# A change to a kernel

A Trainium2 kernel in raw Bass. Each change is traced through the code before it is run; then its result is given, and at the end why.

## The inputs

From the reference program:

~~~python
kernel_name = 'mk_conv_preact_d2_conv_nchw32_21909f'
_drawn_inputs = setup_inputs
def setup_inputs(seed: int = 0):
    np.random.seed(seed)
    _w = jnp.asarray
    def _rec_inputs():
        import jax
        import jax.numpy as jnp
        _gk = jax.random.key(seed)
        x = -0.000125 + 0.9999 * jax.random.normal(jax.random.fold_in(_gk, 1), (16, 32, 256, 256), jnp.float32)
        return x
    x = _rec_inputs()
    def _L0_conv_setup():
        import jax, jax.numpy as jnp
        import numpy as np
        MODES1 = 16
        MODES2 = 16
        key = jax.random.key(seed)
        k1, k2, k3 = jax.random.split(key, 3)
        B, Cin, Cout, H, W = (16, 32, 32, 256, 256)
        scale = (1.0 / (Cin * Cout)) ** 0.5
        x = jax.random.normal(k1, (B, Cin, H, W), dtype=jnp.float32)
        w_real = jax.random.normal(k2, (Cin, Cout, MODES1, MODES2), dtype=jnp.float32) * scale
        w_imag = jax.random.normal(k3, (Cin, Cout, MODES1, MODES2), dtype=jnp.float32) * scale
        return {'x': x, 'w_real': w_real, 'w_imag': w_imag}
    _L0_conv_all = _L0_conv_setup()
    _L0_conv_in = {k: v for k, v in _L0_conv_all.items() if k in ('w_real', 'w_imag', )}
    del _L0_conv_all
    def _L1_conv_setup():
        import jax, jax.numpy as jnp
        import numpy as np
        key = jax.random.key(seed)
        k1, k2, k3 = jax.random.split(key, 3)
        x = jax.random.normal(k1, (8, 32, 128, 128), dtype=jnp.float32)
        weight = jax.random.normal(k2, (32, 32, 3, 3), dtype=jnp.float32)
        bias = jax.random.normal(k3, (32,), dtype=jnp.float32)
        return {'x': x, 'weight': weight, 'bias': bias, 'stride': 1, 'padding': 1}
    _L1_conv_all = _L1_conv_setup()
    _L1_conv_in = {k: v for k, v in _L1_conv_all.items() if k in ('weight', 'bias', )}
    del _L1_conv_all
    return {
        "x": x,
        "L0_conv_w_real": _L0_conv_in["w_real"],
        "L0_conv_w_imag": _L0_conv_in["w_imag"],
        "L1_conv_weight": _L1_conv_in["weight"],
        "L1_conv_bias": _L1_conv_in["bias"],
    }
def setup_inputs(seed=0):
    import zlib
    import numpy as np
    out = dict(_drawn_inputs(seed))
    spreads = {}
    factors = {'L0_conv_w_real': 8.0, 'L0_conv_w_imag': 8.0, 'L1_conv_weight': 4.816}
    for name, (base, spread) in spreads.items():
        noise = np.random.default_rng([zlib.crc32(name.encode()), seed]).standard_normal(out[name].shape)
        drawn = base * np.exp(spread * noise) if base else spread * noise
        out[name] = jnp.asarray(drawn.astype(out[name].dtype))
    for name, factor in factors.items():
        out[name] = (out[name] * factor).astype(out[name].dtype)
    return out
~~~

## The kernel

This version passes the check below. Parts that the changes do not touch are left out, as marked.

~~~python
import concourse.bass as bass
from concourse import mybir
from contextlib import ExitStack
B, C, H, W = 16, 32, 256, 256
N = H * W
M = 16
P = 128
EPS = 1e-5
K3 = 3
FFT = 512
CUT = (FFT - H) // 2
OUTW = H + K3 - 1 - CUT
NBLK = 33
COL0 = W - 4 * NBLK
TAPW = 4 + K3 - 1
X_UP = 4096.0
W_UP = 1024.0
O_DOWN = 2.0 ** -13
T_DOWN = 2.0 ** -4
E_UP = 1024.0
G_UP = 64.0
K_UP = 1024.0
def bass_spectral_then_conv(nc: bass.Bass, x, w_real, w_imag, conv_w, conv_b,
                            cf_d, l_d, cst_d, e_d, ident_d, rep_d, m2_d, mg_d, dw_d, sel_d, out, samples=B):
    f32, f16 = mybir.dt.float32, mybir.dt.float16
    ALU, ACT, AX = mybir.AluOpType, mybir.ActivationFunctionType, mybir.AxisListType
    ctx = ExitStack()
    with ctx:
        def sb(name, shape, dt):
            return ctx.enter_context(nc.sbuf_tensor(name, shape, dt))
        def sem(name):
            return ctx.enter_context(nc.semaphore(name))
        img = [sb(f"img{k}", [P, 2, C, W], f32) for k in range(2)]
# ... lines 34 to 38 left out
        prod_oo = shared[0:32, 512:1024]
        ospec = shared[0:32, 1024:1536]
        prod_ox = shared[0:32, 1536:2048]
# ... lines 42 to 48 left out
        opair = sb("opair", [P, 2, 4, M, 2], f32)
        ostat = sb("ostat", [P, C, 32], f16)
        half = sb("half", [P, 3, 512], f32)
        edge = sb("edge", [P, 2, 9 * P], f32)
        edgeT = sb("edgeT", [2 * NBLK, P], f32)
        gn = sb("gn", [P, 2, NBLK, OUTW], f16)
        prod_sum = sb("prod_sum", [32, 2, C], f32)
        junk = sb("junk", [P, C], f32)
        edge_out = sb("edge_out", [NBLK, 2, P], f32)
        wconv = sb("wconv", [P, 2, K3, TAPW * C], f16)
        bias_rows = sb("bias_rows", [P, C], f32)
# ... lines 60 to 64 left out
        ident = sb("ident", [P, P], f32)
# ... lines 66 to 68 left out
        mask_g = sb("mask_g", [P, C], f32)
        dw_is = sb("dw_is", [P, 4], f32)
        sel = sb("sel", [32, 2 * P], f32)
        nu = sb("nu", [P, 12], f32)
        sc = sb("sc", [P, 32], f32)
        bank = [ctx.enter_context(nc.psum_tensor(f"bank{k}", [P, 512], f32)) for k in range(8)]
        MAXES, NU0, RNU0, NU1, RNU1, ALPHA, BETA, NUV, NUV2, NUM, BIAS_CD = range(11)
        MU, MS, MUSQ, VAR, VE, RS, XS, DC, DOX, DOO, U0, SIG, A0, A1, A2, GS, GB, ROOT, ROOT2 = range(19)
        def col(t, k, n=1):
            return t[:, k:k + n]
# ... lines 79 to 91 left out
        loaded = [[sem(f"loaded{k}{q}") for q in range(4)] for k in range(2)]
# ... lines 93 to 100 left out
        var1_ready = sem("var1_ready")
        dev1_ready = sem("dev1_ready")
# ... lines 103 to 114 left out
        prods_ready = sem("prods_ready")
        s2_mm = sem("s2_mm")
        s2_read = sem("s2_read")
# ... lines 118 to 120 left out
        t_lo = sem("t_lo")
        s_mm = sem("s_mm")
        x1_up = sem("x1_up")
        s_copied = sem("s_copied")
        x1_low = sem("x1_low")
        edge_packed = sem("edge_packed")
        edge_moved = sem("edge_moved")
        packed = sem("packed")
        corner_mm = sem("corner_mm")
        z_ready = sem("z_ready")
# ... lines 131 to 139 left out
        conv_added = sem("conv_added")
        stored = [[sem(f"stored{t}{q}") for q in range(4)] for t in range(2)]
        act_step = sem("act_step")
        dve_step = sem("dve_step")
        dve_setup = sem("dve_setup")
        pe_setup = sem("pe_setup")
        PIECES = [(u, j) for u in range(9) for j in range(4 * u, min(4 * u + 5, NBLK))]
        SLOTS = [7, 4, 4] + [2, 2, 1] * 5 + [1]
        S2_SLOT = 6
        assert sum(SLOTS) == len(PIECES) == 41
        def pieces_in(slot):
            return PIECES[sum(SLOTS[:slot]):sum(SLOTS[:slot + 1])]
        def banks_ending_in(slot):
            return [u for u, j in pieces_in(slot) if j == min(4 * u + 4, NBLK - 1)]
        def conv_ps(u):
            return bank[4 + (u + (u >= 5)) % 2]
        EDGE_J = [(0, 8), (8, 16), (16, 24), (24, NBLK)]
        CORNER = [(4 * k, min(4 * k + 4, NBLK)) for k in range(9)]
        QS = (3, 2, 1, 0)
        xr = x.rearrange("b (q c) (t p) w -> b t q p c w", q=4, t=2)
        outr = out.rearrange("b (q c) (t p) w -> b t q p c w", q=4, t=2)
        LAST = samples - 1
        PAIRS = (samples - 2) // 2
        def over_samples(eng, step):
            step(0, 0, 0)
            if PAIRS:
                with eng.Fori(0, PAIRS) as p:
                    step(2 * p + 1, p, 1)
                    step(2 * p + 2, p + 1, 0)
            step(LAST, LAST // 2, 1)
        def corner(v, part):
            if v < 9:
                j0, j1 = CORNER[v]
                w = P * (j1 - j0)
                return half[:, v % 3, 0:w], w, gn[:, part, j0:j1, 2:OUTW]
            return half[:, v % 3, 0:2 * NBLK], 2 * NBLK, gn[:, part, :, 0:2]
        def corner_in(z, v):
            return z.rearrange("p (j h) -> p j h", h=P) if v < 9 else z.rearrange("p (r j) -> p j r", r=2)
        block = ctx.enter_context(nc.Block())
        @block.sync
        def _(sp):
            for dst, src in ((cf, cf_d), (lt, l_d), (cst, cst_d), (et, e_d), (ident, ident_d), (rep, rep_d),
                             (mask2, m2_d), (mask_g, mg_d), (dw_is, dw_d), (sel, sel_d)):
                sp.dma_start(dst[:], src).then_inc(tables_in, 16)
            sp.dma_start(shared[0:C, 0:288].rearrange("c (o k) -> c o k", k=9),
                         conv_w.rearrange("o c a b -> c o (a b)")).then_inc(weights_in, 16)
            sp.dma_start(nu[0:C, BIAS_CD:BIAS_CD + 1], conv_b.rearrange("(c a) -> c a", a=1)).then_inc(weights_in, 16)
            for s in range(4):
                for ri, w in enumerate((w_real, w_imag)):
                    sp.dma_start(img[1][32 * s:32 * s + 32, ri].rearrange("p c w -> p (c w)"),
                                 w.rearrange("i o m n -> i (o m n)")).then_inc(weights_in, 16)
            for q in QS:
                for t in range(2):
                    sp.dma_start(img[0][:, t, 8 * q:8 * q + 8, :], xr[0, t, q]).then_inc(loaded[0][q], 16)
            sp.wait_ge(weights_done, 2)
            for q in QS:
                for t in range(2):
                    sp.dma_start(img[1][:, t, 8 * q:8 * q + 8, :], xr[1, t, q]).then_inc(loaded[1][q], 16)
            def turn_over(n, k, load):
                def send(t, first=0):
                    for q in QS:
                        sp.dma_start(outr[n - 1, t, q, first:P], img[1 - k][first:P, t, 8 * q:8 * q + 8, :])\
                            .then_inc(stored[t][q], 16)
                def fetch(t, *qs):
                    for q in qs:
                        sp.dma_start(img[1 - k][:, t, 8 * q:8 * q + 8, :], xr[n + 1, t, q]).then_inc(loaded[1 - k][q], 16)
                sp.wait_ge(x1_low, 16 * n)
                send(1, OUTW - CUT)
                sp.wait_ge(edge_done, n)
                sp.dma_start(out[n - 1, :, CUT:OUTW, :].rearrange("c h w -> h c w"), img[1 - k][0:OUTW - CUT, 1])\
                    .then_inc(edge_stored, 16)
                if load:
                    for q in QS:
                        sp.wait_ge(stored[1][q], 16 * n)
                    sp.wait_ge(edge_stored, 16 * n)
                    fetch(1, *QS)
                sp.wait_ge(conv_added, 9 * n)
                send(0)
                if load:
                    for qs in ((3,), (2,), (1, 0)):
                        for q in qs:
                            sp.wait_ge(stored[0][q], 16 * n)
                        fetch(0, *qs)
            if PAIRS:
                with sp.Fori(2, PAIRS + 2) as p:
                    turn_over(2 * p - 3, 1, True)
                    turn_over(2 * p - 2, 0, True)
            turn_over(LAST, 1, False)
            turn_over(samples, 0, False)
            for t in range(2):
                for q in range(4):
                    sp.wait_ge(stored[t][q], 16 * samples)
            sp.wait_ge(edge_stored, 16 * samples)
        @block.tensor
        def _(pe):
# ... lines 235 to 245 left out
            def conv_edge(n):
                pe.wait_ge(g_lo, 10 * n + 10)
                for i in range(2):
                    pairs = [(OUTW - 1, 1), (OUTW - 2, 2)] if i == 0 else [(OUTW - 1, 2)]
                    terms = [(r, a, gh, wh) for r, a in pairs for gh, wh in ((0, 0), (0, 1), (1, 0))]
                    for k, (r, a, gh, wh) in enumerate(terms):
                        nc.tensor.matmul(bank[6][0:NBLK, i * P:i * P + 64], gn[:, gh, :, r],
                                         wconv[:, wh, a, 4 * C:6 * C], start=(k == 0), stop=False, skip_group_check=True)
                        last = nc.tensor.matmul(bank[6][0:NBLK - 1, i * P:i * P + P], gn[:, gh, 1:NBLK, r],
                                                wconv[:, wh, a, 0:4 * C], start=False, stop=(k == len(terms) - 1),
                                                skip_group_check=True)
                last.then_inc(edge_mm, 1)
            def conv_piece(n, u, j):
                if u == 0 and j == 0:
                    pe.wait_ge(g_lo, 10 * n + 10)
                if j == 4 * u and u >= 2:
                    pe.wait_ge(conv_added, 9 * n + (u - 1 if u < 5 or u > 6 else 5))
                lo = 0 if j > 4 * u else 4
                hi = TAPW if j < 4 * u + 4 else 4
                at = (j - 1 - 4 * u + (1 if lo else 0)) * P
                jobs = [(a, gh, wh) for gh, wh in ((0, 0), (0, 1), (1, 0)) for a in range(K3)]
                ends = j == min(4 * u + 4, NBLK - 1)
                for k, (a, gh, wh) in enumerate(jobs):
                    last = nc.tensor.matmul(conv_ps(u)[:, at:at + (hi - lo) * C], gn[:, gh, j, 2 - a:2 - a + P],
                                            wconv[:, wh, a, lo * C:hi * C], start=(j == 4 * u and k == 0),
                                            stop=(ends and k == len(jobs) - 1), skip_group_check=True)
                if ends:
                    last.then_inc(conv_mm, 1)
            def corner_turn(n, v):
                if v >= 2:
                    pe.wait_ge(z_ready, 10 * n + v - 1)
                if v < 9:
                    pe.wait_ge(packed, 9 * n + v + 1)
                    for j in range(CORNER[v][1] - CORNER[v][0]):
                        last = nc.tensor.transpose(bank[6 + v % 2][:, P * j:P * j + P],
                                                   half[:, v % 3, P * j:P * j + P], ident[:, :])
                else:
                    pe.wait_ge(edge_moved, 64 * n + 64)
                    last = nc.tensor.transpose(bank[6 + v % 2][:, 0:2 * NBLK], edgeT[:, :], ident[0:2 * NBLK, 0:2 * NBLK])
                last.then_inc(corner_mm, 1)
            def conv_slot(n, slot):
                for u, j in pieces_in(slot):
                    if (u, j) == (6, 24):
                        pe.wait_ge(s2_read, n + 2)
                    conv_piece(n, u, j)
            def step(n, use, k):
                prev = n - 1
                has_prev = not isinstance(n, int) or n > 0
                if has_prev:
                    pe.wait_ge(x1_up, 16 * n)
                    pe.wait_ge(s_copied, 16 * n)
                for i, q in enumerate(QS):
                    pe.wait_ge(loaded[k][q], 32 * (use + 1))
                    if i > 0 or has_prev:
                        pe.wait_ge(cols_sb, 4 * n + i)
# ... lines 301 to 304 left out
                                img[k][:, t, 8 * q + j:8 * q + j + 5:4, :], start=(t == 0), stop=(t == 1))
                    last.then_inc(cols_mm, 1)
                    if has_prev:
                        corner_turn(prev, 2 * i)
                    pe.wait_ge(cols_sb, 4 * n + i + 1)
                    if i > 0 or has_prev:
                        pe.wait_ge(turn_sb, 4 * n + i)
# ... lines 312 to 314 left out
                                                       colsum[:, i % 2, e * W + h * P:e * W + h * P + P], ident[:, :])
                    last.then_inc(turn_mm, 1)
                    if has_prev:
                        corner_turn(prev, 2 * i + 1)
                pe.wait_ge(moments_ready, n + 1)
                nc.tensor.matmul(bank[2][:, 0:P], ones[:, :], moments[:, :, :, :], start=True, stop=True).then_inc(sums_mm, 1)
                if has_prev:
                    corner_turn(prev, 8)
                pe.wait_ge(turn_sb, 4 * n + 4)
                for g in range(4):
                    for k4 in range(4):
# ... lines 326 to 328 left out
                                                lt[:, k4, :], start=(k4 == 0), stop=(k4 == 3))
                last.then_inc(spec_mm, 1)
                if has_prev:
                    corner_turn(prev, 9)
                    conv_edge(prev)
                    conv_slot(prev, 0)
                pe.wait_ge(xdiag_ready, 4 * n + 4)
# ... lines 336 to 357 left out
                def over_w(r):
                    if r == 1:
                        pe.wait_ge(ospec_ready, n + 1)
                    for o in range(2):
                        for c in range(4):
                            last = nc.tensor.matmul(bank[r % 2][32 * c:32 * c + 32, o * W:o * W + W],
                                                    ostat[:, 2 * r + o, :], cst[:, :], start=True, stop=True)
                    last.then_inc(t_mm, 1)
# ... lines 366 to 390 left out
            over_samples(pe, step)
            pe.wait_ge(x1_up, 16 * samples)
            pe.wait_ge(s_copied, 16 * samples)
            for v in range(10):
                corner_turn(LAST, v)
            conv_edge(LAST)
            pe.wait_ge(conv_added, 9 * LAST)
            for u, j in PIECES:
                conv_piece(LAST, u, j)
        @block.scalar
        def _(act):
            def edge_out_copy(n):
                act.wait_ge(edge_mm, n + 1)
                src = bank[6][:, 0:2 * P].rearrange("p (i f) -> p i f", i=2)
                nc.scalar.activation(edge_out[0:32, :, :], src[0:32], ACT.Copy, scale=nu[0:32, BETA:BETA + 1])
                nc.scalar.activation(edge_out[32:33, :, 0:64], src[32:33, :, 0:64], ACT.Copy,
                                     scale=nu[32:33, BETA:BETA + 1]).then_inc(edge_sb, 1)
                act.wait_ge(edge_sb, n + 1)
            def edge_out_send(n, first):
                for q in (first, first + 1):
                    j0, j1 = EDGE_J[q]
                    if q >= 2:
                        act.wait_ge(edge_added, 3 * n + q - 1)
                    for i in range(2):
                        act.dma_start(edge[i:i + 1, q % 2, 0:P * (j1 - j0)].rearrange("p (j f) -> p j f", f=P),
                                      edge_out[j0:j1, i, :]).then_inc(edge_back[q % 2], 16)
# ... lines 417 to 423 left out
            def pack(n, k, v):
                if v == 0:
                    act.wait_ge(x1_low, 16 * n + 16)
                if v >= 3:
                    act.wait_ge(g_lo, 10 * n + v - 2)
                j0, j1 = CORNER[v]
                src = img[k][:, 1, :, COL0 + 4 * j0:COL0 + 4 * j1].rearrange("p c w -> p w c")
                nc.scalar.activation(half[:, v % 3, 0:P * (j1 - j0)].rearrange("p (w c) -> p w c", c=C), src, ACT.Copy)\
                    .then_inc(packed, 1)
# ... lines 433 to 443 left out
            def step(n, use, k):
# ... lines 445 to 490 left out
                pairs = opair[:, :, :, :, :].rearrange("p r s n e -> p r (s n) e")
                nc.scalar.activation(pairs[:, 0, :, 0], pairs[:, 1, :, 1], ACT.Copy).then_inc(act_step, 1)
                nc.scalar.activation(pairs[:, 0, :, 1], pairs[:, 1, :, 0], ACT.Copy, scale=-1.0).then_inc(act_step, 1)
                act.wait_ge(act_step, 6 * n + 6)
                src = opair[:, :, :, :, :].rearrange("p r s n e -> p (r s) (n e)").unsqueeze(2).broadcast_to([P, 8, 4, 32])
                nc.scalar.activation(obroad, src, ACT.Copy).then_inc(obroad_ready, 1)
                if has_prev:
                    edge_out_send(n - 1, 2)
                act.wait_ge(oturn_mm, n + 1)
                for ri in range(2):
                    dst = ostat[:, :, :].rearrange("p o (g r s) -> p r s g o", g=4, r=2)[:, ri]
                    nc.scalar.activation(dst, bank[ri][:, :].rearrange("p (s g o) -> p s g o", s=4, g=4),
                                         ACT.Copy, scale=O_DOWN).then_inc(ostat_hi, 1)
                nc.scalar.activation(ospec, bank[1][0:32, :], ACT.Copy).then_inc(ospec_ready, 1)
                def rows_hi(r):
                    act.wait_ge(t_mm, 16 * n + r + 1)
                    nc.scalar.activation(trow[r % 2], bank[r % 2][:, :], ACT.Copy, scale=T_DOWN).then_inc(t_hi, 1)
                rows_hi(0)
                for r in range(16):
# ... lines 510 to 513 left out
                        act.wait_ge(x1_low, 16 * n + r - 1)
                    nc.scalar.activation(half[:, r % 2, :], bank[3 + 4 * (r % 2)][:, :], ACT.Copy,
                                         scale=col(nu, ALPHA)).then_inc(s_copied, 1)
                    if r == 8:
                        act.wait_ge(var1_ready, n + 1)
                        nc.scalar.activation(col(sc, ROOT), col(sc, A0), ACT.Sqrt).then_inc(dev1_ready, 1)
                    if r in (9, 15):
                        q = r // 12
                        act.wait_ge(x1_up, 16 * n + 8 * q + 8)
                        if q > 0:
                            act.wait_ge(edge_moved, 64 * n + 32)
                        elif has_prev:
                            act.wait_ge(edge_moved, 64 * n)
                        dst = edge[96:P, :, :].rearrange("p a b -> p (a b)")[:, 0:NBLK * 64]\
                            .rearrange("p (j c) -> p j c", c=16)
                        src = img[k][96:P, 0, 16 * q:16 * q + 16, COL0:W].rearrange("p c w -> p w c")
                        nc.scalar.activation(dst, src, ACT.Copy).then_inc(edge_packed, 1)
                        act.wait_ge(edge_packed, 2 * n + q + 1)
                        if q == 0 and has_prev:
                            act.wait_ge(corner_mm, 10 * n)
                        for i in range(2):
                            act.dma_start(
                                edgeT[NBLK * i:NBLK * i + NBLK, :].rearrange("p (d c) -> p d c", d=4)[:, :, 16 * q:16 * q + 16],
                                edge[P - 2 + i:P - 1 + i, :, :].rearrange("p a b -> p (a b)")[:, 0:NBLK * 64]
                                .rearrange("p (j d c) -> p j d c", d=4, c=16)).then_inc(edge_moved, 16)
                if has_prev:
                    act.wait_ge(edge_done, n)
            over_samples(act, step)
# ... lines 542 to 551 left out
        def _(pool):
            nc.gpsimd.memset(xdiag[:, :, :, :], 0.0).then_inc(cleared, 1)
            nc.gpsimd.memset(edge_out[:, :, :], 0.0).then_inc(cleared, 1)
            nc.gpsimd.memset(bias_rows[:, :], 0.0).then_inc(cleared, 1)
            pool.wait_ge(cleared, 3)
            for c in range(4):
                pool.dma_start(bias_rows[32 * c:32 * c + 1, :], conv_b.rearrange("(a c) -> a c", a=1)).then_inc(bias_in, 16)
            def edge_add(n, k):
                for q, (j0, j1) in enumerate(EDGE_J):
                    w0, w1 = 4 * j0, min(4 * j1, OUTW)
                    pool.wait_ge(edge_back[q % 2], 64 * n + 32 * (q // 2) + 32)
                    rows = img[k][0:2, 1, :, w0:w1]
                    src = edge[0:2, q % 2, 0:C * (w1 - w0)].rearrange("p (w o) -> p o w", o=C)
                    nc.gpsimd.tensor_tensor(rows, rows, src, ALU.add).then_inc(edge_added if q < 3 else edge_done, 1)
            def low_half(n, v):
                pool.wait_ge(g_hi, 10 * n + v + 1)
                z, w, hi = corner(v, 0)
                nc.gpsimd.tensor_tensor(corner(v, 1)[2], corner_in(z, v), hi, ALU.subtract).then_inc(g_lo, 1)
            def step(n, use, k):
                if not isinstance(n, int) or n > 0:
                    for v in range(10):
                        low_half(n - 1, v)
                    edge_add(n - 1, 1 - k)
                for r in range(16):
                    pool.wait_ge(s_copied, 16 * n + r + 1)
                    part = img[k][:, 1, 2 * r:2 * r + 2, :].rearrange("p c w -> p (c w)")
                    nc.gpsimd.tensor_tensor(part, part, half[:, r % 2, :], ALU.add).then_inc(x1_low, 1)
            over_samples(pool, step)
            for v in range(10):
                low_half(LAST, v)
            edge_add(LAST, 1)
        @block.vector
        def _(dve):
            nc.vector.memset(ones[:, :], 1.0).then_inc(ones_set, 1)
            count = [0]
            def link(ins):
                count[0] += 1
                ins.then_inc(dve_setup, 1)
                dve.wait_ge(dve_setup, count[0])
# ... lines 591 to 650 left out
            def conv_add(n, k, u):
                dve.wait_ge(conv_mm, 9 * n + u + 1)
                if u == 0:
                    dve.wait_ge(edge_packed, 2 * n + 2)
                w = min(16, OUTW - 16 * u)
                x1 = img[k][:, 0, :, 16 * u:16 * u + w]
                ps = conv_ps(u)[:, 0:w * C].rearrange("p (w o) -> p o w", o=C)
                nc.vector.scalar_tensor_tensor(x1, ps, col(nu, BETA), x1, ALU.mult, ALU.add).then_inc(conv_added, 1)
            def step(n, use, k):
                has_prev = not isinstance(n, int) or n > 0
                at = [0]
                def conv_adds(slot):
                    if has_prev:
                        for u in banks_ending_in(slot):
                            conv_add(n - 1, 1 - k, u)
                def then(ins):
                    at[0] += 1
                    ins.then_inc(dve_step, 1)
                    dve.wait_ge(dve_step, STEPS * n + at[0])
                def rsqrt(to, v, asked, root):
                    dve.wait_ge(asked, n + 1)
                    dve.wait_ge(root, n + 1)
                    then(nc.vector.reciprocal(col(sc, to), col(sc, ROOT)))
                    then(nc.vector.tensor_tensor(col(sc, ROOT2), col(sc, to), col(sc, to), ALU.mult))
                    then(nc.vector.tensor_tensor(col(sc, ROOT2), col(sc, ROOT2), col(sc, v), ALU.mult))
                    then(nc.vector.tensor_scalar(col(sc, ROOT2), col(sc, ROOT2), -0.5, 1.5, ALU.mult, ALU.add))
                    then(nc.vector.tensor_tensor(col(sc, to), col(sc, to), col(sc, ROOT2), ALU.mult))
# ... lines 678 to 729 left out
                    last = nc.vector.tensor_tensor(prod_ox[:, P * s:P * s + P].rearrange("p (g c) -> p g c", g=4), xt[:, s],
                                                   ospec[:, P * s:P * s + P].rearrange("p (g c) -> p g c", g=4), ALU.mult)
                last.then_inc(xt_read, 1)
                def s2_squares():
                    then(nc.vector.tensor_tensor(prod_oo, ospec, ospec, ALU.mult))
                    then(nc.vector.tensor_scalar(prod_oo[:, 0:C], prod_oo[:, 0:C], sel[:, P:P + 1], None, ALU.mult))
                def s2_over_modes():
                    dve.wait_ge(xt_read, n + 1)
                    for i, prod in enumerate((prod_ox, prod_oo)):
                        last = nc.vector.tensor_reduce(prod_sum[:, i, :], prod.rearrange("p (k c) -> p c k", c=C), AX.X, ALU.add)
                    last.then_inc(prods_ready, 1)
                def s2_by_group():
                    dve.wait_ge(s2_mm, n + 1)
                    for i, to in enumerate((DOX, DOO, U0)):
                        last = nc.vector.tensor_tensor_reduce(out=junk[:, :], in0=bank[5][:, C * i:C * i + C], in1=mask_g[:, :],
                                                              scale=1.0, scalar=0.0, op0=ALU.mult, op1=ALU.add,
                                                              accum_out=col(sc, to))
                        if i < 2:
                            then(last)
                    last.then_inc(s2_read, 1)
                def s2_scalars():
                    dve.wait_ge(s2_read, n + 1)
                    ve, rs, var0 = (col(sc, a) for a in (VE, RS, VAR))
                    then(nc.vector.tensor_tensor(col(sc, SIG), ve, rs, ALU.mult))
                    then(nc.vector.tensor_tensor(col(sc, A0), col(sc, SIG), col(sc, DOX), ALU.mult))
                    then(nc.vector.scalar_tensor_tensor(col(sc, A0), col(sc, A0), col(nu, NUV), var0, ALU.mult, ALU.add))
                    then(nc.vector.tensor_tensor(col(sc, A1), col(sc, U0), col(sc, U0), ALU.mult))
                    then(nc.vector.tensor_tensor(col(sc, A1), col(sc, DOO), col(sc, A1), ALU.subtract))
                    then(nc.vector.scalar_tensor_tensor(col(sc, A0), col(sc, A1), col(nu, NUV2), col(sc, A0), ALU.mult, ALU.add))
                    nc.vector.tensor_scalar(col(sc, A0), col(sc, A0), 0.0, EPS, ALU.max, ALU.add).then_inc(var1_ready, 1)
                def s2_scalars_end():
                    rsqrt(A1, A0, var1_ready, dev1_ready)
                    then(nc.vector.tensor_scalar(col(sc, GS), col(sc, A1), G_UP, None, ALU.mult))
                    then(nc.vector.scalar_tensor_tensor(col(sc, A2), col(sc, U0), col(nu, NUM), col(sc, MU), ALU.mult, ALU.add))
                    then(nc.vector.tensor_tensor(col(sc, A2), col(sc, A2), col(nu, BIAS_CD), ALU.add))
                    nc.vector.scalar_tensor_tensor(col(sc, GB), col(sc, A2), -1.0, col(sc, GS), ALU.mult, ALU.mult)\
                        .then_inc(znorm_scalars, 1)
                def add_x(r):
                    dve.wait_ge(s_mm, 32 * n + 2 * r + 1)
                    part = img[k][:, 0, 2 * r:2 * r + 2, :].rearrange("p c w -> p (c w)")
                    nc.vector.scalar_tensor_tensor(part, bank[2 + 4 * (r % 2)][:, :], col(nu, ALPHA), part, ALU.mult, ALU.add)\
                        .then_inc(x1_up, 1)
                def rows_lo(r):
                    dve.wait_ge(t_hi, 16 * n + r + 1)
                    lo = trow[r % 2][64:P, :]
                    nc.vector.scalar_tensor_tensor(lo, bank[r % 2][64:P, :], T_DOWN, lo, ALU.mult, ALU.subtract).then_inc(t_lo, 1)
                rows_lo(0)
                beside = {0: s2_squares, 1: s2_over_modes, 4: s2_by_group, 6: s2_scalars, 9: s2_scalars_end}
                for r in range(16):
                    if r < 15:
                        rows_lo(r + 1)
                    add_x(r)
                    if r in beside:
                        beside[r]()
                    conv_adds(2 + r)
                conv_adds(18)
                assert at[0] == STEPS, at[0]
            STEPS = DVE_STEPS
            setup()
            over_samples(dve, step)
            for u in range(9):
                conv_add(LAST, 1, u)
O_SCALE_INV = 2.0 ** -15
DVE_STEPS = 34
def _tables():
    import numpy as np
    p = np.arange(P)
    m = np.arange(M)
    def halves(a):
        hi = a.astype(np.float16)
        return hi, (a - hi).astype(np.float16)
    h = np.arange(2)[None, :, None] * P + p[:, None, None]
    ang = 2 * np.pi * (h * m % H) / H
    cf = np.concatenate([np.cos(ang), np.sin(ang)], -1).astype(np.float32)
    ang = 2 * np.pi * (h * m % W) / W
    lt = np.zeros((P, 4, 96), np.float32)
    for half in range(2):
        c, s = np.cos(ang[:, half]), np.sin(ang[:, half])
        lt[:, half, 0:32:2], lt[:, half, 1:32:2] = -s, c
        lt[:, 2 + half, 0:32:2], lt[:, 2 + half, 1:32:2] = -c, -s
    w = np.arange(W)
    ang = 2 * np.pi * (m[:, None] * w % W) / W
    hi, lo = halves(np.stack([np.cos(ang), np.sin(ang)], 1).reshape(32, W))
    cst = np.concatenate([hi, lo, hi, lo], 0)
    g, r, s = np.meshgrid(np.arange(4), np.arange(2), np.arange(4), indexing="ij")
    mm = (4 * g + s).reshape(32, 1)
    rr = r.reshape(32, 1)
    hh = np.arange(H)
    ang = 2 * np.pi * (mm * hh % H) / H
    e = np.where(rr == 0, np.cos(ang), -np.sin(ang))
    e[4] = 1.0
    hi, lo = halves(e * E_UP)
    et = np.concatenate([hi, lo, hi, lo], 0).reshape(P, 2, P)
    c = np.arange(C)
    same = (p[:, None] % C) // 2 == c // 2
    mask2 = np.repeat(same[:, :, None] / 512.0, 2, 2).astype(np.float32)
    sel = np.zeros((32, 2 * P), np.float32)
    sel[1, :P] = 1
    sel[:, P] = 1
    sel[0, P], sel[1, P] = 0, 2
    return {"cf": cf, "lt": lt, "cst": cst, "et": et, "ident": np.eye(P, dtype=np.float32),
            "rep": (p % C == c[:, None]).astype(np.float32), "mask2": mask2,
            "mg": same.astype(np.float32), "dw": (p[:, None] // C == np.arange(4)).astype(np.float32), "sel": sel}
_INS = ["x", "L0_conv_w_real", "L0_conv_w_imag", "L1_conv_weight", "L1_conv_bias"]
def kernel(**inputs):
# ... lines 835 to 840 left out
    for name, a in [(n, inputs[n]) for n in _INS] + list(_tables().items()):
        a = _np.ascontiguousarray(a)
        arrays[f"in_{name}_dram"] = a
        args.append(nc.dram_tensor(f"in_{name}_dram", a.shape, _mybir.dt.from_np(a.dtype), kind="ExternalInput").ap())
    o = nc.dram_tensor("out_0_dram", (B, C, H, W), _mybir.dt.float32, kind="ExternalOutput").ap()
# ... lines 846 to 849 left out
~~~

## The check

Each version is built for the chip and then run in the instruction-level simulator with its race detector on. The run must end, and the outputs must be finite and agree with the reference within bounds. A version can fail by a data race, a semaphore race, a deadlock, NaN or inf, wrong values, a read of memory that it has not written, or a refusal by the build. The simulator fills memory that was never written with NaN and refuses most reads of bytes that still belong to an earlier tile.

## Change 1, to the kernel above

~~~diff
--- before.py
+++ after.py
@@ -49,11 +49,10 @@
         opair = sb("opair", [P, 2, 4, M, 2], f32)
         ostat = sb("ostat", [P, C, 32], f16)
         half = sb("half", [P, 3, 512], f32)
-        edge = sb("edge", [P, 2, 9 * P], f32)
-        edgeT = sb("edgeT", [2 * NBLK, P], f32)
+        edge = sb("edge", [2, 2, 9 * P], f32)
         gn = sb("gn", [P, 2, NBLK, OUTW], f16)
         prod_sum = sb("prod_sum", [32, 2, C], f32)
-        junk = sb("junk", [P, C], f32)
+        junk = sb("junk", [P, 3 * C], f32)
         edge_out = sb("edge_out", [NBLK, 2, P], f32)
         wconv = sb("wconv", [P, 2, K3, TAPW * C], f16)
         bias_rows = sb("bias_rows", [P, C], f32)
@@ -123,8 +122,6 @@
         x1_up = sem("x1_up")
         s_copied = sem("s_copied")
         x1_low = sem("x1_low")
-        edge_packed = sem("edge_packed")
-        edge_moved = sem("edge_moved")
         packed = sem("packed")
         corner_mm = sem("corner_mm")
         z_ready = sem("z_ready")
@@ -144,15 +141,16 @@
         dve_setup = sem("dve_setup")
         pe_setup = sem("pe_setup")
         PIECES = [(u, j) for u in range(9) for j in range(4 * u, min(4 * u + 5, NBLK))]
-        SLOTS = [7, 4, 4] + [2, 2, 1] * 5 + [1]
+        SLOTS = [7, 4, 4] + [3, 3, 2, 2] + [3] * 5 + [1] + [0] * 6
         S2_SLOT = 6
         assert sum(SLOTS) == len(PIECES) == 41
+        S2_WAIT, ROOT_WAIT, ROOT_STEP = 6, 4, 6
         def pieces_in(slot):
             return PIECES[sum(SLOTS[:slot]):sum(SLOTS[:slot + 1])]
         def banks_ending_in(slot):
             return [u for u, j in pieces_in(slot) if j == min(4 * u + 4, NBLK - 1)]
         def conv_ps(u):
-            return bank[4 + (u + (u >= 5)) % 2]
+            return bank[4 + u % 2]
         EDGE_J = [(0, 8), (8, 16), (16, 24), (24, NBLK)]
         CORNER = [(4 * k, min(4 * k + 4, NBLK)) for k in range(9)]
         QS = (3, 2, 1, 0)
@@ -174,7 +172,7 @@
                 return half[:, v % 3, 0:w], w, gn[:, part, j0:j1, 2:OUTW]
             return half[:, v % 3, 0:2 * NBLK], 2 * NBLK, gn[:, part, :, 0:2]
         def corner_in(z, v):
-            return z.rearrange("p (j h) -> p j h", h=P) if v < 9 else z.rearrange("p (r j) -> p j r", r=2)
+            return z.rearrange("p (j h) -> p j h", h=P) if v < 9 else z.rearrange("p (j r) -> p j r", r=2)
         block = ctx.enter_context(nc.Block())
         @block.sync
         def _(sp):
@@ -196,15 +194,14 @@
                 for t in range(2):
                     sp.dma_start(img[1][:, t, 8 * q:8 * q + 8, :], xr[1, t, q]).then_inc(loaded[1][q], 16)
             def turn_over(n, k, load):
-                def send(t, first=0):
-                    for q in QS:
-                        sp.dma_start(outr[n - 1, t, q, first:P], img[1 - k][first:P, t, 8 * q:8 * q + 8, :])\
-                            .then_inc(stored[t][q], 16)
-                def fetch(t, *qs):
-                    for q in qs:
-                        sp.dma_start(img[1 - k][:, t, 8 * q:8 * q + 8, :], xr[n + 1, t, q]).then_inc(loaded[1 - k][q], 16)
+                def send(t, q, first=0):
+                    sp.dma_start(outr[n - 1, t, q, first:P], img[1 - k][first:P, t, 8 * q:8 * q + 8, :])\
+                        .then_inc(stored[t][q], 16)
+                def fetch(t, q):
+                    sp.dma_start(img[1 - k][:, t, 8 * q:8 * q + 8, :], xr[n + 1, t, q]).then_inc(loaded[1 - k][q], 16)
                 sp.wait_ge(x1_low, 16 * n)
-                send(1, OUTW - CUT)
+                for q in QS:
+                    send(1, q, OUTW - CUT)
                 sp.wait_ge(edge_done, n)
                 sp.dma_start(out[n - 1, :, CUT:OUTW, :].rearrange("c h w -> h c w"), img[1 - k][0:OUTW - CUT, 1])\
                     .then_inc(edge_stored, 16)
@@ -212,14 +209,16 @@
                     for q in QS:
                         sp.wait_ge(stored[1][q], 16 * n)
                     sp.wait_ge(edge_stored, 16 * n)
-                    fetch(1, *QS)
+                    for q in QS:
+                        fetch(1, q)
                 sp.wait_ge(conv_added, 9 * n)
-                send(0)
-                if load:
-                    for qs in ((3,), (2,), (1, 0)):
-                        for q in qs:
-                            sp.wait_ge(stored[0][q], 16 * n)
-                        fetch(0, *qs)
+                send(0, QS[0])
+                for i, q in enumerate(QS):
+                    if i < 3:
+                        send(0, QS[i + 1])
+                    if load:
+                        sp.wait_ge(stored[0][q], 16 * n)
+                        fetch(0, q)
             if PAIRS:
                 with sp.Fori(2, PAIRS + 2) as p:
                     turn_over(2 * p - 3, 1, True)
@@ -259,7 +258,7 @@
                 if u == 0 and j == 0:
                     pe.wait_ge(g_lo, 10 * n + 10)
                 if j == 4 * u and u >= 2:
-                    pe.wait_ge(conv_added, 9 * n + (u - 1 if u < 5 or u > 6 else 5))
+                    pe.wait_ge(conv_added, 9 * n + u - 1)
                 lo = 0 if j > 4 * u else 4
                 hi = TAPW if j < 4 * u + 4 else 4
                 at = (j - 1 - 4 * u + (1 if lo else 0)) * P
@@ -271,29 +270,34 @@
                                             stop=(ends and k == len(jobs) - 1), skip_group_check=True)
                 if ends:
                     last.then_inc(conv_mm, 1)
-            def corner_turn(n, v):
+            def corner_turn(n, k, v):
                 if v >= 2:
                     pe.wait_ge(z_ready, 10 * n + v - 1)
+                if v == 0:
+                    pe.wait_ge(x1_up, 16 * n + 16)
+                    pe.wait_ge(s_copied, 16 * n + 16)
                 if v < 9:
                     pe.wait_ge(packed, 9 * n + v + 1)
                     for j in range(CORNER[v][1] - CORNER[v][0]):
                         last = nc.tensor.transpose(bank[6 + v % 2][:, P * j:P * j + P],
                                                    half[:, v % 3, P * j:P * j + P], ident[:, :])
                 else:
-                    pe.wait_ge(edge_moved, 64 * n + 64)
-                    last = nc.tensor.transpose(bank[6 + v % 2][:, 0:2 * NBLK], edgeT[:, :], ident[0:2 * NBLK, 0:2 * NBLK])
+                    for j in range(NBLK):
+                        for d in range(4):
+                            last = nc.tensor.matmul(bank[6 + v % 2][32 * d:32 * d + 32, 2 * j:2 * j + 2],
+                                                    img[k][96:P, 0, :, COL0 + 4 * j + d], ident[96:P, P - 2:P],
+                                                    start=True, stop=True)
                 last.then_inc(corner_mm, 1)
             def conv_slot(n, slot):
                 for u, j in pieces_in(slot):
-                    if (u, j) == (6, 24):
+                    if (u, j) == (5, 20):
                         pe.wait_ge(s2_read, n + 2)
                     conv_piece(n, u, j)
             def step(n, use, k):
                 prev = n - 1
                 has_prev = not isinstance(n, int) or n > 0
                 if has_prev:
-                    pe.wait_ge(x1_up, 16 * n)
-                    pe.wait_ge(s_copied, 16 * n)
+                    pe.wait_ge(t_lo, 16 * n)
                 for i, q in enumerate(QS):
                     pe.wait_ge(loaded[k][q], 32 * (use + 1))
                     if i > 0 or has_prev:
@@ -305,7 +309,7 @@
                                 img[k][:, t, 8 * q + j:8 * q + j + 5:4, :], start=(t == 0), stop=(t == 1))
                     last.then_inc(cols_mm, 1)
                     if has_prev:
-                        corner_turn(prev, 2 * i)
+                        corner_turn(prev, 1 - k, 2 * i)
                     pe.wait_ge(cols_sb, 4 * n + i + 1)
                     if i > 0 or has_prev:
                         pe.wait_ge(turn_sb, 4 * n + i)
@@ -315,11 +319,11 @@
                                                        colsum[:, i % 2, e * W + h * P:e * W + h * P + P], ident[:, :])
                     last.then_inc(turn_mm, 1)
                     if has_prev:
-                        corner_turn(prev, 2 * i + 1)
+                        corner_turn(prev, 1 - k, 2 * i + 1)
                 pe.wait_ge(moments_ready, n + 1)
                 nc.tensor.matmul(bank[2][:, 0:P], ones[:, :], moments[:, :, :, :], start=True, stop=True).then_inc(sums_mm, 1)
                 if has_prev:
-                    corner_turn(prev, 8)
+                    corner_turn(prev, 1 - k, 8)
                 pe.wait_ge(turn_sb, 4 * n + 4)
                 for g in range(4):
                     for k4 in range(4):
@@ -329,7 +333,7 @@
                                                 lt[:, k4, :], start=(k4 == 0), stop=(k4 == 3))
                 last.then_inc(spec_mm, 1)
                 if has_prev:
-                    corner_turn(prev, 9)
+                    corner_turn(prev, 1 - k, 9)
                     conv_edge(prev)
                     conv_slot(prev, 0)
                 pe.wait_ge(xdiag_ready, 4 * n + 4)
@@ -392,7 +396,7 @@
             pe.wait_ge(x1_up, 16 * samples)
             pe.wait_ge(s_copied, 16 * samples)
             for v in range(10):
-                corner_turn(LAST, v)
+                corner_turn(LAST, 1, v)
             conv_edge(LAST)
             pe.wait_ge(conv_added, 9 * LAST)
             for u, j in PIECES:
@@ -494,8 +498,6 @@
                 act.wait_ge(act_step, 6 * n + 6)
                 src = opair[:, :, :, :, :].rearrange("p r s n e -> p (r s) (n e)").unsqueeze(2).broadcast_to([P, 8, 4, 32])
                 nc.scalar.activation(obroad, src, ACT.Copy).then_inc(obroad_ready, 1)
-                if has_prev:
-                    edge_out_send(n - 1, 2)
                 act.wait_ge(oturn_mm, n + 1)
                 for ri in range(2):
                     dst = ostat[:, :, :].rearrange("p o (g r s) -> p r s g o", g=4, r=2)[:, ri]
@@ -514,28 +516,11 @@
                         act.wait_ge(x1_low, 16 * n + r - 1)
                     nc.scalar.activation(half[:, r % 2, :], bank[3 + 4 * (r % 2)][:, :], ACT.Copy,
                                          scale=col(nu, ALPHA)).then_inc(s_copied, 1)
-                    if r == 8:
+                    if r == ROOT_STEP:
                         act.wait_ge(var1_ready, n + 1)
                         nc.scalar.activation(col(sc, ROOT), col(sc, A0), ACT.Sqrt).then_inc(dev1_ready, 1)
-                    if r in (9, 15):
-                        q = r // 12
-                        act.wait_ge(x1_up, 16 * n + 8 * q + 8)
-                        if q > 0:
-                            act.wait_ge(edge_moved, 64 * n + 32)
-                        elif has_prev:
-                            act.wait_ge(edge_moved, 64 * n)
-                        dst = edge[96:P, :, :].rearrange("p a b -> p (a b)")[:, 0:NBLK * 64]\
-                            .rearrange("p (j c) -> p j c", c=16)
-                        src = img[k][96:P, 0, 16 * q:16 * q + 16, COL0:W].rearrange("p c w -> p w c")
-                        nc.scalar.activation(dst, src, ACT.Copy).then_inc(edge_packed, 1)
-                        act.wait_ge(edge_packed, 2 * n + q + 1)
-                        if q == 0 and has_prev:
-                            act.wait_ge(corner_mm, 10 * n)
-                        for i in range(2):
-                            act.dma_start(
-                                edgeT[NBLK * i:NBLK * i + NBLK, :].rearrange("p (d c) -> p d c", d=4)[:, :, 16 * q:16 * q + 16],
-                                edge[P - 2 + i:P - 1 + i, :, :].rearrange("p a b -> p (a b)")[:, 0:NBLK * 64]
-                                .rearrange("p (j d c) -> p j d c", d=4, c=16)).then_inc(edge_moved, 16)
+                    if r == 1 and has_prev:
+                        edge_out_send(n - 1, 2)
                 if has_prev:
                     act.wait_ge(edge_done, n)
             over_samples(act, step)
@@ -651,7 +636,7 @@
             def conv_add(n, k, u):
                 dve.wait_ge(conv_mm, 9 * n + u + 1)
                 if u == 0:
-                    dve.wait_ge(edge_packed, 2 * n + 2)
+                    dve.wait_ge(corner_mm, 10 * n + 10)
                 w = min(16, OUTW - 16 * u)
                 x1 = img[k][:, 0, :, 16 * u:16 * u + w]
                 ps = conv_ps(u)[:, 0:w * C].rearrange("p (w o) -> p o w", o=C)
@@ -730,38 +715,62 @@
                     last = nc.vector.tensor_tensor(prod_ox[:, P * s:P * s + P].rearrange("p (g c) -> p g c", g=4), xt[:, s],
                                                    ospec[:, P * s:P * s + P].rearrange("p (g c) -> p g c", g=4), ALU.mult)
                 last.then_inc(xt_read, 1)
-                def s2_squares():
-                    then(nc.vector.tensor_tensor(prod_oo, ospec, ospec, ALU.mult))
-                    then(nc.vector.tensor_scalar(prod_oo[:, 0:C], prod_oo[:, 0:C], sel[:, P:P + 1], None, ALU.mult))
-                def s2_over_modes():
+                def s2():
+                    def step_done(ins):
+                        at[0] += 1
+                        ins.then_inc(dve_step, 1)
+                    def previous_step():
+                        dve.wait_ge(dve_step, STEPS * n + at[0])
+                    step_done(nc.vector.tensor_tensor(prod_oo, ospec, ospec, ALU.mult))
+                    yield
+                    previous_step()
+                    step_done(nc.vector.tensor_scalar(prod_oo[:, 0:C], prod_oo[:, 0:C], sel[:, P:P + 1], None, ALU.mult))
                     dve.wait_ge(xt_read, n + 1)
-                    for i, prod in enumerate((prod_ox, prod_oo)):
-                        last = nc.vector.tensor_reduce(prod_sum[:, i, :], prod.rearrange("p (k c) -> p c k", c=C), AX.X, ALU.add)
-                    last.then_inc(prods_ready, 1)
-                def s2_by_group():
+                    nc.vector.tensor_reduce(prod_sum[:, 0, :], prod_ox.rearrange("p (k c) -> p c k", c=C), AX.X, ALU.add)
+                    yield
+                    previous_step()
+                    nc.vector.tensor_reduce(prod_sum[:, 1, :], prod_oo.rearrange("p (k c) -> p c k", c=C), AX.X, ALU.add)\
+                        .then_inc(prods_ready, 1)
+                    for _ in range(S2_WAIT):
+                        yield
                     dve.wait_ge(s2_mm, n + 1)
                     for i, to in enumerate((DOX, DOO, U0)):
-                        last = nc.vector.tensor_tensor_reduce(out=junk[:, :], in0=bank[5][:, C * i:C * i + C], in1=mask_g[:, :],
-                                                              scale=1.0, scalar=0.0, op0=ALU.mult, op1=ALU.add,
-                                                              accum_out=col(sc, to))
-                        if i < 2:
-                            then(last)
-                    last.then_inc(s2_read, 1)
-                def s2_scalars():
+                        step_done(nc.vector.tensor_tensor_reduce(
+                            out=junk[:, i * C:i * C + C], in0=bank[5][:, C * i:C * i + C], in1=mask_g[:, :],
+                            scale=1.0, scalar=0.0, op0=ALU.mult, op1=ALU.add, accum_out=col(sc, to)))
+                    nc.vector.tensor_tensor(col(sc, SIG), col(sc, VE), col(sc, RS), ALU.mult).then_inc(s2_read, 1)
+                    yield
                     dve.wait_ge(s2_read, n + 1)
-                    ve, rs, var0 = (col(sc, a) for a in (VE, RS, VAR))
-                    then(nc.vector.tensor_tensor(col(sc, SIG), ve, rs, ALU.mult))
-                    then(nc.vector.tensor_tensor(col(sc, A0), col(sc, SIG), col(sc, DOX), ALU.mult))
-                    then(nc.vector.scalar_tensor_tensor(col(sc, A0), col(sc, A0), col(nu, NUV), var0, ALU.mult, ALU.add))
-                    then(nc.vector.tensor_tensor(col(sc, A1), col(sc, U0), col(sc, U0), ALU.mult))
-                    then(nc.vector.tensor_tensor(col(sc, A1), col(sc, DOO), col(sc, A1), ALU.subtract))
-                    then(nc.vector.scalar_tensor_tensor(col(sc, A0), col(sc, A1), col(nu, NUV2), col(sc, A0), ALU.mult, ALU.add))
+                    previous_step()
+                    nc.vector.tensor_tensor(col(sc, A0), col(sc, SIG), col(sc, DOX), ALU.mult)
+                    nc.vector.scalar_tensor_tensor(col(sc, A2), col(sc, U0), col(nu, NUM), col(sc, MU), ALU.mult, ALU.add)
+                    step_done(nc.vector.tensor_tensor(col(sc, A1), col(sc, U0), col(sc, U0), ALU.mult))
+                    yield
+                    previous_step()
+                    nc.vector.scalar_tensor_tensor(col(sc, A0), col(sc, A0), col(nu, NUV), col(sc, VAR), ALU.mult, ALU.add)
+                    nc.vector.tensor_tensor(col(sc, A2), col(sc, A2), col(nu, BIAS_CD), ALU.add)
+                    step_done(nc.vector.tensor_tensor(col(sc, A1), col(sc, DOO), col(sc, A1), ALU.subtract))
+                    yield
+                    previous_step()
+                    step_done(nc.vector.scalar_tensor_tensor(col(sc, A0), col(sc, A1), col(nu, NUV2), col(sc, A0),
+                                                             ALU.mult, ALU.add))
+                    yield
+                    previous_step()
                     nc.vector.tensor_scalar(col(sc, A0), col(sc, A0), 0.0, EPS, ALU.max, ALU.add).then_inc(var1_ready, 1)
-                def s2_scalars_end():
-                    rsqrt(A1, A0, var1_ready, dev1_ready)
-                    then(nc.vector.tensor_scalar(col(sc, GS), col(sc, A1), G_UP, None, ALU.mult))
-                    then(nc.vector.scalar_tensor_tensor(col(sc, A2), col(sc, U0), col(nu, NUM), col(sc, MU), ALU.mult, ALU.add))
-                    then(nc.vector.tensor_tensor(col(sc, A2), col(sc, A2), col(nu, BIAS_CD), ALU.add))
+                    for _ in range(ROOT_WAIT):
+                        yield
+                    dve.wait_ge(dev1_ready, n + 1)
+                    dve.wait_ge(var1_ready, n + 1)
+                    y, t = col(sc, A1), col(sc, ROOT2)
+                    for ins in (lambda: nc.vector.reciprocal(y, col(sc, ROOT)),
+                                lambda: nc.vector.tensor_tensor(t, y, y, ALU.mult),
+                                lambda: nc.vector.tensor_tensor(t, t, col(sc, A0), ALU.mult),
+                                lambda: nc.vector.tensor_scalar(t, t, -0.5, 1.5, ALU.mult, ALU.add),
+                                lambda: nc.vector.tensor_tensor(y, y, t, ALU.mult),
+                                lambda: nc.vector.tensor_scalar(col(sc, GS), y, G_UP, None, ALU.mult)):
+                        step_done(ins())
+                        yield
+                        previous_step()
                     nc.vector.scalar_tensor_tensor(col(sc, GB), col(sc, A2), -1.0, col(sc, GS), ALU.mult, ALU.mult)\
                         .then_inc(znorm_scalars, 1)
                 def add_x(r):
@@ -774,14 +783,15 @@
                     lo = trow[r % 2][64:P, :]
                     nc.vector.scalar_tensor_tensor(lo, bank[r % 2][64:P, :], T_DOWN, lo, ALU.mult, ALU.subtract).then_inc(t_lo, 1)
                 rows_lo(0)
-                beside = {0: s2_squares, 1: s2_over_modes, 4: s2_by_group, 6: s2_scalars, 9: s2_scalars_end}
+                rest = s2()
                 for r in range(16):
+                    next(rest, None)
                     if r < 15:
                         rows_lo(r + 1)
+                    next(rest, None)
                     add_x(r)
-                    if r in beside:
-                        beside[r]()
                     conv_adds(2 + r)
+                assert next(rest, "over") == "over"
                 conv_adds(18)
                 assert at[0] == STEPS, at[0]
             STEPS = DVE_STEPS
@@ -790,7 +800,7 @@
             for u in range(9):
                 conv_add(LAST, 1, u)
 O_SCALE_INV = 2.0 ** -15
-DVE_STEPS = 34
+DVE_STEPS = 30
 def _tables():
     import numpy as np
     p = np.arange(P)
~~~

### Trace

**1. The diff in order.**
- `edge` shrinks to 2 partitions, `edgeT` goes, `junk` becomes [P, 96].
- `edge_packed` and `edge_moved` go.
- `SLOTS` is refilled; `conv_ps` alternates banks 4/5 plainly; `S2_WAIT, ROOT_WAIT, ROOT_STEP = 6, 4, 6`.
- `corner_in` for v = 9 reads `(j r)`.
- `turn_over` interleaves top-half stores and loads.
- `conv_piece` wait becomes `9 * n + u - 1`; the `s2_read` wait moves to (5, 20).
- `corner_turn` gains k and, at v = 0, waits on `x1_up` and `s_copied`; v = 9 becomes 132 matmuls into bank 7.
- PE's step opens with `t_lo` instead of `x1_up`/`s_copied`.
- ACT: `edge_out_send(n - 1, 2)` moves to r == 1, the root to r == 6, the edge packing goes.
- DVE: u = 0 waits `corner_mm`; the s2 helpers become a generator; `DVE_STEPS` becomes 30.

**2. Space and names.** `edge` keeps 9216 bytes per partition, `edgeT` frees 512, `junk` adds 256: a net fall. The remaining printed accesses to `edge` use partitions 0 and 1 only. Printed code holds no further use of the removed semaphores. Other uses of `junk`, if any, are among left-out lines.

**3. Corner 9 values.** The lhsT is `img[k][96:P, 0, :, COL0 + 4 * j + d]`, [32, 32]; rhs is `ident[96:P, P - 2:P]`, [32, 2]. Column r of rhs is one at partition 126 + r, so out[c, r] is image row 126 + r, channel c, stored at partition 32d + c, column 2j + r. The old path put row 126 + i at column 33i + j, partition 32d + c. The new `(j r) -> p j r` matches the new order. Last trip: j = 32, d = 3 reads column 124 + 128 + 3 = 255 and writes columns 64:66, inside the 66 that `corner` takes.

**4. Corner 9 legality.** Are row tile 96 and column tile 32d allowed? The Trainium skill's TensorE page lists starts 0/32/64/96 for both. All 132 share one row tile, so the prohibition on different row tiles in one bank is not touched among them. Every matmul has `start=True`; each clears bits in its bank × quadrant, never data, and none accumulates later, so earlier columns survive. Older readers of bank 7 (v = 7) are covered by `z_ready, 10 * n + 8`.

**5. Corner 9 image hazards.** Could it see columns before `add_x` or after `conv_add`? At v = 0 PE waits `x1_up, 16 * n + 16`, so all sixteen adds have landed. `conv_add` u = 0 waits `corner_mm, 10 * n + 10`, and u = 1..8 follow on DVE. SP's reload of t = 0 waits for `conv_added, 9 * n` and then `stored`. Parity: `corner_turn(prev, 1 - k, ...)` inside a step, k = 1 for LAST = 15. All agree.

**6. Slots.** Sums: 7, 11, 15, 18, 21, 23, 25, 28, 31, 34, 37, 40, 41, then zeros; 19 entries, total 41. Banks end at pieces 4, 9, 14, ..., 39, 40, thus u = 0 in slot 0, 1 in 1, 2 in 2, 3 in 4, 4 in 6, 5 in 8, 6 in 10, 7 in 11, 8 in 12. Since `conv_adds(2 + r)` runs at r, u = 3 is added at r = 2 and u = 4 at r = 4.
u = 4 starts in slot 4 and needs u = 2 (r = 0). u = 6 starts in slot 8 and needs u = 4 (r = 4). u = 8 in slot 12 needs u = 6 (r = 8). No wait looks forward.

**7. Bank 5 and s2.** u = 3 uses bank 5 and is finished by slot 4; u = 5 reuses it in slot 7 behind `s2_read, n + 2` with n = prev, which is the current step's increment. In slot 6 only u = 4 in bank 4 is open. The s2 matmul's own lines are left out; `S2_SLOT` stays 6, and its needs, `prods_ready` and bank 5 drained, are met at DVE r = 1 and r = 2.

**8. Generator by calls.** Trip r makes calls 2r + 1 and 2r + 2. Call 1 squares; 2 scales and reduces; 3 reduces and signals `prods_ready`; six yields fill calls 3..8. Call 9 (r = 4) waits `s2_mm`. Before it DVE has issued `rows_lo(0..4)` and `add_x(0..3)`. Could PE need more before s2? A slot 2 + r placed at trip 4 needs at most those for the visible bank rotation; the exact PE line is left out.
Call 13 (r = 6) signals `var1_ready`; yields fill 13..16; call 17 (r = 8) waits `dev1_ready`. ACT takes the root at r = 6, which asks only for work DVE has already issued. Calls 17..22 do the six root steps, call 23 (r = 11) writes GB and ends, so the closing assert holds.

**9. Missing waits inside the generator.** Several instructions now carry no increment. Call 10 writes A0, A2, A1 and marks only A1; call 11 waits for that mark. VectorE is a strict FIFO per the skill's TensorE page, so A0 and A2 precede the marked one. Call 11 repeats this; call 12 waits before using A1 and A0. SIG carries `s2_read`, which call 10 waits for, with `dve_step` covering the reduces. `prods_ready` sits on the second reduce, after the first on the same queue. The three `junk` outputs are disjoint. GB waits for GS, and A2's last write preceded a waited mark.

**10. Step count.** Old s2: 2 + 2 + 6 + 8 = 18. New: 2 + 3 + 1 + 1 + 1 + 6 = 14. 34 − 18 + 14 = 30, equal to `DVE_STEPS`.

**11. Later edge send.** Pool's step finishes `edge_add(n - 1)` before its r loop, so `x1_low` depends on q = 2 and 3 being sent. ACT's half-slot wait `16 * n + r - 1` first needs a new increment at r = 2; at r = 1 it is 16n, already met. The send comes at r = 1, before that. No cycle. The final `edge_done` wait still protects `edge` and `edge_out`.

**12. PE's earlier start.** `t_lo, 16 * n` frees banks 0 and 1, since `rows_lo` itself waits for `t_hi`. Banks 2, 3, 6, 7 may still be read until corner 0, which waits for both halves before the turn stage. The bank of the column sums is left out; nothing printed puts it outside 0/1. Banks 4/5 are drained by r = 10, before `rows_lo(15)` at r = 14.

**13. Removed ACT waits.** `corner_mm, 10 * n` guarded `edgeT` only, now gone. `half` reuse at r = 0 follows `s_mm`, which PE issues after `conv_edge` waited `g_lo, 10 * n + 10`.

**14. SP.** Stores go q = 3, then 2 before waiting on 3, and so on: four stores, each reload behind its own `stored[0][q]`. Counts are unchanged.

**15. Weighing.** No fault was found in printed lines. The riskiest new access is PE's direct read of `img[k][96:P, 0]`, closed by `x1_up, 16 * n + 16` before and `corner_mm, 10 * n + 10` after. Residual doubt lies in the left-out column-sum bank and s2 placement. The forecast is a pass.

Verdict before the run: it passes the check (chance of passing: 82 in 100).

### Result

The version passed the check.

## Why change 1 passed

A near version deadlocked:

~~~text
DeadlockException: Deadlock detected!
simulate(): machine quiescent with 12 timeline(s) still parked — deadlock:
  Core 0: ACT waits for PE, PE waits for DVE, DVE waits for ACT.
  The program has branches, so an instruction said to be still to come may never run.
  Core 0: ACT is stuck at I-4595 (EventSemaphore, just before kernel.py:517): s_mm (Sem150) is 18 and must be >= 20. PE I-681 (Matmult, kernel.py:381) would add 1, but comes 1 instruction after I-680, where PE is stuck; 109 more instructions would add to it.
[cut]
~~~

From that version to this one:

~~~diff
--- before.py
+++ after.py
@@ -142,8 +142,8 @@
         pe_setup = sem("pe_setup")
         PIECES = [(u, j) for u in range(9) for j in range(4 * u, min(4 * u + 5, NBLK))]
-        SLOTS = [7, 4, 4] + [3] * 8 + [2] + [0] * 7
-        S2_SLOT = 7
+        SLOTS = [7, 4, 4] + [3, 3, 2, 2] + [3] * 5 + [1] + [0] * 6
+        S2_SLOT = 6
         assert sum(SLOTS) == len(PIECES) == 41
-        S2_WAIT, ROOT_WAIT, ROOT_STEP = 6, 3, 9
+        S2_WAIT, ROOT_WAIT, ROOT_STEP = 6, 4, 6
         def pieces_in(slot):
             return PIECES[sum(SLOTS[:slot]):sum(SLOTS[:slot + 1])]
@@ -151,5 +151,5 @@
             return [u for u, j in pieces_in(slot) if j == min(4 * u + 4, NBLK - 1)]
         def conv_ps(u):
-            return bank[4 + (u + (u >= 5)) % 2]
+            return bank[4 + u % 2]
         EDGE_J = [(0, 8), (8, 16), (16, 24), (24, NBLK)]
         CORNER = [(4 * k, min(4 * k + 4, NBLK)) for k in range(9)]
@@ -259,5 +259,5 @@
                     pe.wait_ge(g_lo, 10 * n + 10)
                 if j == 4 * u and u >= 2:
-                    pe.wait_ge(conv_added, 9 * n + (u - 1 if u < 5 or u > 6 else 5))
+                    pe.wait_ge(conv_added, 9 * n + u - 1)
                 lo = 0 if j > 4 * u else 4
                 hi = TAPW if j < 4 * u + 4 else 4
@@ -291,5 +291,5 @@
             def conv_slot(n, slot):
                 for u, j in pieces_in(slot):
-                    if (u, j) == (6, 24):
+                    if (u, j) == (5, 20):
                         pe.wait_ge(s2_read, n + 2)
                     conv_piece(n, u, j)
~~~

The near version broke at the root handshake. DVE's generator stops on `dve.wait_ge(dev1_ready, n + 1)`; ACT supplies it only at `r == ROOT_STEP`, after its own half for that r. Two calls run per DVE trip, and `var1_ready` is signalled in call 13.

In the near version `ROOT_WAIT` 3 fills calls 13 to 15, so call 16, the second of r = 7, waits before `add_x(7)`. By then DVE has issued `rows_lo(0..8)` and `add_x(0..6)`. ACT takes the root at r = 9. In the message `s_mm` is 18 and must reach 20: r = 9 of sample 0, so no convolution slot is running. PE is stuck on DVE, likely for `add_x(7)` or `rows_lo(9)` (its waiting line is left out), and DVE waits for ACT. That closes the cycle.

Here `S2_WAIT, ROOT_WAIT, ROOT_STEP = 6, 4, 6` moves the wait to call 17, the first of r = 8, when `rows_lo(0..8)` and `add_x(0..7)` are issued. ACT's root needs only r = 6, whose inputs are issued already. The deciding rule comes from the code: the root's ACT trip must not need work that DVE issues after its wait. The slot and bank edits play no part in that stop.

The trace in hindsight. Step 8 decided it: it counts call 17 at r = 8 and finds that the root at r = 6 "asks only for work DVE has already issued", exactly the condition the near version broke. Recounted, 13 to 16 filled, 17 to 22 for six steps and 23 at r = 11 agree, as do the counts 18 and 14 in step 10 and the slots in step 6. Steps 7 and 12 rested on left-out PE lines for the s2 matmul and the column-sum bank; the simulator pass settles both for the checker. Step 9 rests on VectorE's FIFO order for unmarked instructions; on a chip that is not run.

To carry over. When a cross-engine request and its answer are placed at fixed loop trips, count what the waiting engine has issued before its wait and compare it with what the answering engine needs to reach its trip.
